# A change to a kernel

A Trainium2 kernel in raw Bass. Each change is traced through the code before it is run; then its result is given, and at the end why.

## The inputs

From the reference program:

~~~python
kernel_name = 'mk_flamingo_gated_d1_seqx_r4_1efb4c'
~~~

The reference program's inputs, by name, type and shape:

~~~text
x: float32 [8, 256, 512]
ctx_512: float32 [8, 256, 128]
g_xattn: float32 [1]
g_ffn: float32 [1]
L0_xattn_q_norm_w: float32 [512]
L0_xattn_k_norm_w: float32 [128]
L0_xattn_w_out: float32 [512, 512]
L0_ffn_A: float32 [64, 16, 512]
L0_ffn_B: float32 [64, 512, 16]
L0_ffn_W: float32 [512, 512]
L0_ffn_bias: float32 [512]
~~~

## The kernel

This version passes the check below. Parts that the changes do not touch are left out, as marked.

~~~python
import numpy as np
import concourse.bass as bass
from concourse import mybir
from contextlib import ExitStack
F32 = mybir.dt.float32
F32R = mybir.dt.float32r
BF16 = mybir.dt.bfloat16
ALU = mybir.AluOpType
ACT = mybir.ActivationFunctionType
AX = mybir.AxisListType
P = 128
BATCHES, SEQ, DIM = 8, 256, 512
TILES = SEQ // P
HEADS, KV = 16, 4
HD = DIM // HEADS
GROUP = HEADS // KV
CTX = KV * HD
CHUNKS = DIM // P
ADAPTERS, RANK, TOPK = 64, 16, 4
PER_CHUNK = P // RANK
ROUTES = ADAPTERS // PER_CHUNK
EPS = 1e-5
SCALE = HD ** -0.5
NEG = -1e30
LOWEST = -3.0e38
SHIFT_ROW = 3 * HD
CONST_COLS = {}
# ... lines 28 to 32 left out
N_CONST = _at
N_KEPT = CONST_COLS["mask"][1]
BANKS = 6
def _unit_order():
    u = []
    for v in range(4):
        u += [("A", "scores", 4 * v + k) for k in range(4)] + [("F", "vecs", v)]
    u += [("A", "maxT", 0), ("F", "ssq", 0)]
    u += [("A", "st", n) for n in range(4)]
    u += [("A", "st", n) for n in range(4, 6)] + [("F", "maskT", 0)]
    u += [("F", "spread", v) for v in range(4)] + [("A", "st", n) for n in range(6, 8)]
    u += [("-", "none", n) for n in range(4)]
    u += [("A", "pv", 0), ("A", "pv", 1)] + [("A", "st", n) for n in range(8, 12)]
    u += [("-", "none", n) for n in range(4, 6)]
    u += [("N", "qkT", 0), ("N", "qkT", 1), ("N", "qkT", 2)]
    u += [("A", "pv", 2), ("A", "pv", 3), ("F", "vsum", 0)]
    u += [("-", "none", n) for n in range(6, 9)]
    u += [("A", "proj", 0), ("A", "proj", 1), ("A", "yT", 0), ("A", "yT", 1)]
    return u
UNITS = _unit_order()
PLACE = {(kind, n): at for at, (_, kind, n) in enumerate(UNITS)}
def bank_of(kind, n):
    return PLACE[(kind, n)] % BANKS
def held_before(kind, n, here, before):
    at = PLACE[(kind, n)]
    for k in range(at - 1, -1, -1):
        if k % BANKS == at % BANKS and UNITS[k][0] in here:
            return (*UNITS[k], 0)
    for k in range(len(UNITS) - 1, -1, -1):
        if k % BANKS == at % BANKS and UNITS[k][0] in before:
            return (*UNITS[k], 1)
    return None
FIRST = ([(0, "qkT", 2, 1), (0, "qkT", 0, 5)] + [(0, "scores", k, (0, 2, 3, 4)[k]) for k in range(4)] + [(0, "qkT", 1, 1)]
# ... lines 66 to 70 left out
FIRST_BANK = {(b, kind, n): k for b, kind, n, k in FIRST}
def first_held(b, kind, n):
    at = FIRST.index((b, kind, n, FIRST_BANK[b, kind, n]))
    for k in range(at - 1, -1, -1):
        if FIRST[k][3] == FIRST[at][3]:
            return FIRST[k][:3]
    return None
def build(nc, a):
    ctx = ExitStack()
    with ctx:
        def sb(name, shape, dt=F32):
            return ctx.enter_context(nc.sbuf_tensor(name, [P, *shape], dt))
        def sem(name):
            return ctx.enter_context(nc.semaphore(name))
        arena = (nc.sbuf_base + 31) // 32 * 32
        probs0 = sb("probs0", [KV, GROUP * P])
        probs1 = sb("probs1", [KV, 2, GROUP * P])
# ... lines 88 to 103 left out
        x_res = sb("x_res", [TILES, DIM])
# ... lines 105 to 112 left out
        ident, spread_sum, pick, mask = (const[:, slice(*CONST_COLS[k])]
                                         for k in ("ident", "spread_sum", "pick", "mask"))
        ident_bf = sb("ident_bf", [P], BF16)
        expand = sb("expand", [ROUTES, P], BF16)
        ones = sb("ones", [HD])
        gated_bias = sb("gated_bias", [DIM])
        gates = sb("gates", [2])
# ... lines 120 to 137 left out
        at_stack = (nc.sbuf_base + 31) // 32 * 32
# ... lines 139 to 145 left out
        vecs = sb("vecs", [ROUTES, SEQ])
# ... lines 147 to 150 left out
        ssqT = sb("ssqT", [SEQ])
# ... lines 152 to 157 left out
        v_hi = sb("v_hi", [SEQ], F32R)
        v_lo = sb("v_lo", [SEQ], F32R)
        early = x_out[:, :, :].rearrange("p t c -> p (t c)")
        qw_b, kw_b = early[:, 0:DIM], early[:, DIM:DIM + CTX]
        trig = early[:, DIM + CTX:DIM + CTX + 2 * TILES * HD]
        cos, sin = (trig[:, k * TILES * HD:(k + 1) * TILES * HD].rearrange("p (t d) -> p t d", t=TILES)
                    for k in range(2))
        block_maxima = nc.alloc_sbuf_tensor_at("block_maxima", [P, TILES, GROUP, P], F32, offset=at_stack)
        flat_stack = q_stack[:, :, :].rearrange("p h s -> p (h s)")
        shift = flat_stack[:, TILES * DIM:2 * TILES * DIM].rearrange("p (t n q) -> p t n q", t=TILES, n=GROUP)
        ones_r = flat_stack[:, 2 * TILES * DIM:2 * TILES * DIM + P]
        banks = [ctx.enter_context(nc.psum_tensor(f"bank{k}", [P, 512], F32)) for k in range(BANKS)]
        acc = [ctx.enter_context(nc.psum_tensor(f"acc{t}", [P, 512], F32)) for t in range(TILES)]
        def bank(kind, n, b=None):
            if isinstance(b, int) and (b, kind, n) in FIRST_BANK:
                return [*banks, *acc][FIRST_BANK[b, kind, n]]
            return banks[bank_of(kind, n)]
        PER = dict(
            x_loaded=16, ctx_loaded=16, values_loaded=16, res_loaded=16, stacked0=96, stacked1=96, stacked2=96, stacked3=96, shift_stacked=32,
            x_out_free=32,
            yT_done=2, scores_done=16, vecs_done=4, ssq_done=1, maxT_done=1, normT_done=1, st_done=12,
            maskT_done=1, spread_done=4, pv_done=4, vsum_done=1, qkT_done=3, proj_done=2, acc_done=2,
            yT_hi_ready=2, vecs_ready=4, squared=4, ssqT_ready=1, minus_ready=1, exp_done=12, chosenT_ready=1,
            spread_ready=4, o_hi_ready=2, v_hi_ready=1, q_hi_ready=2, k_hi_ready=1,
            yT_lo_ready=2, maxed=32, norms_taken=1, routed=1, row_stats=2, stat_step=8, q_step=6, q_normed=2, shift_ready=1, k_step=5, q_roped=2, k_roped=1, picked=4,
            vsum_ready=1, sums_taken=2, norm_step=4, quotient_ready=2, o_lo_ready=2, v_lo_ready=1, u_hi_ready=2, q_lo_ready=2, k_lo_ready=1,
            x1_ready=2, y_step=4, rms_ready=1, var_ready=2, y_ready=2, out_ready=2, route_step=5, sum_step=2,
            biased=1, masked=8, rooted=1, y_rooted=2, u_lo_ready=2)
        ONCE = ("const_loaded", "trig_loaded", "expand_loaded", "vectors_loaded", "gates_loaded", "w_hi_done",
                *(f"w_{k}_{did}" for k in "oawb" for did in ("loaded", "high", "negated", "added", "low")), "q_tables", "k_tables", "gated", "constants", "expand_ready", "fills", "first_maxima", "first_shift", "exponents")
        S = {k: sem(k) for k in (*PER, *ONCE)}
        def wait(eng, name, batch, done=None):
            eng.wait_ge(S[name], PER[name] * batch + (PER[name] if done is None else done))
        def settled_wait(eng, name, batch, done=None):
            value = PER[name] * batch + (PER[name] if done is None else done)
            if not isinstance(batch, int):
                value = eng.compute_val(value)
                eng.wait_ge(S[name], 1)
            eng.wait_ge(S[name], value)
        def stack_queries(eng, g):
            for part, qs in enumerate((q_hi, q_lo, q_hi)):
                eng.dma_start(q_stack[part * HD:(part + 1) * HD, g * GROUP:(g + 1) * GROUP, :].bitcast(F32),
                              qs[g * HD:(g + 1) * HD].bitcast(F32)).then_inc(S[f"stacked{g}"], 16)
        def stack_keys(eng, g, name):
            for part, ks in enumerate((k_hi, k_hi, k_lo)):
                eng.dma_start(k_stack[part * HD:(part + 1) * HD, g, :].bitcast(F32),
                              ks[g * HD:(g + 1) * HD].bitcast(F32)).then_inc(S[name], 16)
        def in_pieces(w):
            return w[:, :, :].rearrange("p a b -> p (a b)").rearrange("p (c e) -> p c e", e=PIECE)
        def pieces(name):
            cs = [c for c, (of, _) in enumerate(W_PIECES) if of == name]
            return a["weights"][cs[0]:cs[-1] + 1].rearrange("c p e -> p c e")
        def load_weights(eng, name):
            eng.dma_start(in_pieces(w_in[name]), pieces(name)).then_inc(S[f"w_{name}_loaded"], 16)
        READ = {"yT": lambda n: ("yT_lo_ready", n + 1), "scores": lambda n: ("maxed", 2 * n + 2),
                "vecs": lambda n: ("vecs_ready", n + 1), "ssq": lambda n: ("norms_taken", 1),
                "maxT": lambda n: ("minus_ready", 1),
                "st": lambda n: ("exp_done", n + 1), "maskT": lambda n: ("chosenT_ready", 1),
                "spread": lambda n: ("spread_ready", n + 1),
                "pv": lambda n: (("sums_taken", "quotient_ready")[n % 2], n // 2 + 1),
                "vsum": lambda n: ("v_lo_ready", 1), "qkT": lambda n: ("k_lo_ready", 1) if n == 2 else ("q_lo_ready", n + 1),
                "proj": lambda n: ("x1_ready", n + 1)}
        AHEAD = {"A": 0, "F": -1, "N": 1}
        def heads_of(u, first=False):
            g, t, pair = (u % KV, u // (2 * KV), u // KV % 2) if first else (u // 4, u // 2 % 2, u % 2)
            return (GROUP * g + 2 * pair, GROUP * g + 2 * pair + 1), t
        def tile_of(u):
            return (u % KV, 1 if u // KV == 1 else 0, 1 if u >= KV else 0)
        def chain(eng, name, batch):
            count = [0]
            def did(ins, last=False):
                count[0] += 1
                assert count[0] <= PER[name]
                ins.then_inc(S[name], 1)
            def settle():
                wait(eng, name, batch, count[0])
            return did, settle
        def halves(ap, s):
            return ap.rearrange("p (g n s d) -> p g n s d", g=KV, s=2, d=HD // 2)[:, :, :, s, :]
        def run(eng, step):
            step(-1, "NX", "")
            step(0, "ANX", "N")
            with eng.Fori(1, BATCHES - 2) as i:
                step(i, "FANX", "AN")
            step(BATCHES - 2, "FAN", "FAN")
            step(BATCHES - 1, "FA", "FAN")
            step(BATCHES, "F", "FA")
# ... lines 245 to 259 left out
        def _(sp):
            def load_x(n):
                load_rows(n)
                load_ctx(n)
            def load_rows(n):
                sp.dma_start(x_next[:, :, :], a["x"][n].rearrange("(t p) c -> p t c", p=P)
                             ).then_inc(S["x_loaded"], 16)
            def load_ctx(n):
                sp.dma_start(ctx_next[:, :, :], a["ctx"][n].rearrange("(t p) c -> p t c", p=P)
                             ).then_inc(S["ctx_loaded"], 16)
            def load_values(b):
                sp.dma_start(values[:, :, :], a["ctx"][b].rearrange("(t p) c -> p t c", p=P)
                             ).then_inc(S["values_loaded"], 16)
            def load_res(b):
                sp.dma_start(x_res[:, :, :], a["x"][b].rearrange("(t p) c -> p t c", p=P)
                             ).then_inc(S["res_loaded"], 16)
            def step(i, here, before):
# ... lines 277 to 290 left out
                if here == "ANX":
                    wait(sp, "q_normed", 1)
                    load_rows(2)
                    wait(sp, "k_step", 1, 2)
                    load_ctx(2)
                    wait(sp, "st_done", 0)
                if "A" in here and "F" in here:
                    wait(sp, "pv_done", i - 1)
                    load_values(i)
                    if "X" in here:
                        wait(sp, "q_normed", i + 1)
                        load_rows(i + 2)
                    wait(sp, "minus_ready", i)
                    for t in range(TILES):
                        sp.dma_start(q_stack[SHIFT_ROW:SHIFT_ROW + 1, :, t * P:(t + 1) * P].bitcast(F32),
                                     minus_max[t * HEADS:(t + 1) * HEADS, :]).then_inc(S["shift_stacked"], 16)
                    wait(sp, "biased", i - 1)
                    wait(sp, "y_ready", i - 1)
                    load_res(i)
                if "X" in here and "F" in here:
                    wait(sp, "k_step", i + 1, 2)
                    load_ctx(i + 2)
                if "N" in here:
                    wait(sp, "k_lo_ready", i + 1)
                    wait(sp, "q_lo_ready", i + 1)
                    for g in range(KV):
                        stack_queries(sp, g)
                        stack_keys(sp, g, f"stacked{g}")
                if "F" in here:
                    for t in range(TILES):
                        wait(sp, "out_ready", i - 1, t + 1)
                        sp.dma_start(a["out"][i - 1][t * P:(t + 1) * P, :], x_out[:, t, :]
                                     ).then_inc(S["x_out_free"], 16)
            run(sp, step)
            wait(sp, "x_out_free", BATCHES)
        @block.tensor
        def _(pe):
            def step(i, here, before):
                def take(kind, n, implied=None, b=0):
                    if here in ("NX", "ANX"):
                        held = first_held(b, kind, n)
                        if held:
                            batch, k, m = held
                            if k == "maxT":
                                pe.wait_ge(S["minus_ready" if m else "first_shift"], 1)
                            else:
                                name, count = READ[k](m)
                                wait(pe, name, batch, count)
                        return bank(kind, n, b)
                    held = held_before(kind, n, here, before)
                    if held:
                        stage_, k, m, ago = held
                        name, count = READ[k](m)
                        if name != implied:
                            wait(pe, name, i + AHEAD[stage_] - ago, count)
                    return bank(kind, n)
                def products(out, terms, name, first=True, last=True):
                    for k, (l, r) in enumerate(terms):
                        ins = nc.tensor.matmul(out, l, r, start=(first and k == 0),
                                               stop=(last and k == len(terms) - 1), skip_group_check=True)
                    if name:
                        ins.then_inc(S[name], 1)
                f, n = i - 1, i + 1
                def y_transposed(t):
                    wait(pe, "y_ready", i, t + 1)
                    ps = take("yT", t)
                    for c in range(CHUNKS):
                        ins = nc.tensor.transpose(ps[:, c * P:(c + 1) * P], scratch[:, t, c * P:(c + 1) * P], ident)
                    ins.then_inc(S["yT_done"], 1)
                def scores(u):
                    heads, t = heads_of(u)
                    if u % GROUP == 0:
                        g = heads[0] // GROUP
                        wait(pe, f"stacked{g}", i)
                    ps = take("scores", u)
                    keys = (t + 1) * P
                    for k, h in enumerate(heads):
                        ins = nc.tensor.matmul(ps[:, k * SEQ:k * SEQ + keys],
                                               q_stack[0:SHIFT_ROW, h, t * P:(t + 1) * P],
                                               k_stack[0:SHIFT_ROW, h // GROUP, 0:keys], start=True, stop=True)
                    ins.then_inc(S["scores_done"], 1)
# ... lines 372 to 389 left out
                def first_maxima_transposed(t):
                    wait(pe, "maxed", 0, HEADS * (t + 1))
                    ps = take("maxT", t)
                    for c in range(GROUP):
                        ins = nc.tensor.transpose(ps[:, c * P:(c + 1) * P], block_maxima[:, t, c, :], ident)
                    ins.then_inc(S["maxT_done" if t else "first_maxima"], 1)
# ... lines 396 to 428 left out
                def squared_norms():
                    wait(pe, "squared", f)
                    ps = take("ssq", 0)
                    for parity in range(2):
                        for q in range(4):
                            ins = nc.tensor.matmul(ps[q * HD:(q + 1) * HD, 0:SEQ],
                                                   pick[:, parity * HD:(parity + 1) * HD],
                                                   squares[:, 2 * q + parity, :], start=(parity == 0),
                                                   stop=(parity == 1), skip_group_check=True)
                    ins.then_inc(S["ssq_done"], 1)
                def norms_transposed():
                    wait(pe, "ssqT_ready", f)
                    ps = bank("ssq", 0)[:, SEQ:]
                    for t in range(TILES):
                        ins = nc.tensor.transpose(ps[:, t * P:(t + 1) * P], ssqT[:, t * P:(t + 1) * P], ident)
                    ins.then_inc(S["normT_done"], 1)
                def maxima_transposed():
                    wait(pe, "maxed", i)
                    ps = take("maxT", 0)
                    nc.tensor.transpose(ps[0:TILES * HEADS, 0:P], maxima[:, :], ident).then_inc(S["maxT_done"], 1)
                def base(t, start, end):
                    if start == end:
                        return
                    if t == 1 and start == 0 and not A:
                        wait(pe, "out_ready", f - 1)
                    toks = slice(t * P, (t + 1) * P)
                    terms = [(y[:, c, toks], w[:, c, :]) for y, w in
                             ((yT_hi, w_hi["w"]), (yT_lo, w_hi["w"]), (yT_hi, w_lo["w"])) for c in range(CHUNKS)]
                    products(acc[t][:, :], terms[start:end], None, first=(start == 0), last=False)
                def scores_T(u):
                    if u == 0:
                        wait(pe, "shift_stacked", i)
                    ps = take("st", u)
                    g, kb, t = tile_of(u)
                    nc.tensor.matmul(ps[:, :], k_stack[0:SHIFT_ROW + 1, g, kb * P:(kb + 1) * P],
                                     q_stack[0:SHIFT_ROW + 1, g * GROUP:(g + 1) * GROUP, t * P:(t + 1) * P],
                                     start=True, stop=True).then_inc(S["st_done"], 1)
                def mask_transposed():
                    wait(pe, "routed", f)
                    ps = take("maskT", 0)[:, :].bitcast(BF16)
                    for t in range(TILES):
                        ins = nc.tensor.transpose(ps[:, t * P:(t + 1) * P], chosen[:, t, :], ident_bf[:, :])
                    ins.then_inc(S["maskT_done"], 1)
                def mask_spread(v):
                    if v == 0:
                        wait(pe, "chosenT_ready", f)
                    ps = take("spread", v)
                    for k in range(2):
                        ins = nc.tensor.matmul(ps[:, k * SEQ:(k + 1) * SEQ], expand[:, 2 * v + k, :], chosenT[:, :],
                                               start=True, stop=True)
                    ins.then_inc(S["spread_done"], 1)
                def attend(u):
                    t, with_values = u // 2, u % 2
                    if u == 0:
                        wait(pe, "values_loaded", i)
                    if not with_values:
                        wait(pe, "masked", i, 4 * (t + 1))
                        wait(pe, "exp_done", i, (4, 12)[t])
                    ps = take("pv", u)
                    for kb in range(t + 1):
                        for g in range(KV):
                            pr = probs1[:, g, kb, :] if t else probs0[:, g, :]
                            l = values[:, kb, g * HD:(g + 1) * HD] if with_values else ones[:, :]
                            ins = nc.tensor.matmul(ps[g * HD:(g + 1) * HD, :], l, pr, start=(kb == 0),
                                                   stop=(kb == t), skip_group_check=True)
                    ins.then_inc(S["pv_done"], 1)
                def chosen_sum():
                    if not A:
                        ps = take("vsum", 0)
                        for j in range(ROUTES):
                            if j % 2 == 0:
                                wait(pe, "picked", f, j // 2 + 1)
                            ins = nc.tensor.matmul(ps[:, 0:SEQ], spread_sum, vecs[:, j, :], start=(j == 0),
                                                   stop=(j == ROUTES - 1))
                        ins.then_inc(S["vsum_done"], 1)
                        return
                    wait(pe, "vsum_ready", f)
                    ps = take("vsum", 0)
                    nc.tensor.matmul(ps[:, 0:SEQ], spread_sum, ssqT[:, :], start=True, stop=True
                                     ).then_inc(S["vsum_done"], 1)
                def qk_transposed(u, n=n):
                    if u < TILES:
                        wait(pe, "q_roped", n, u + 1)
                    else:
                        wait(pe, "k_roped", n)
                    ps = take("qkT", u, None, n)
                    for c in range(CHUNKS if u < TILES else TILES):
                        src = roped[:, u, c * P:(c + 1) * P] if u < TILES else k_rope[:, c, :]
                        ins = nc.tensor.transpose(ps[:, c * P:(c + 1) * P], src, ident)
                    ins.then_inc(S["qkT_done"], 1)
                def project(t):
                    wait(pe, "o_hi_ready", i, t + 1)
                    ps = take("proj", t)
                    terms = [(o[:, t, c * P:(c + 1) * P], w[:, c, :]) for o, w in
                             ((o_hi, w_hi["o"]), (o_hi, w_lo["o"]), (o_lo, w_hi["o"])) for c in range(CHUNKS)]
                    products(ps[:, :], terms[:2 * CHUNKS], None, last=False)
                    wait(pe, "o_lo_ready", i, t + 1)
                    products(ps[:, :], terms[2 * CHUNKS:], "proj_done", first=False)
                def delta_high(t):
                    toks = slice(t * P, (t + 1) * P)
                    for k in range(2):
                        if t == 0:
                            wait(pe, "u_hi_ready", f, k + 1)
                        products(acc[t][:, :], [(u_hi[:, j, toks], w[:, j, :]) for w in (w_hi["b"], w_lo["b"])
                                                for j in range(4 * k, 4 * k + 4)], None, first=False, last=False)
                def delta_low(t):
                    toks = slice(t * P, (t + 1) * P)
                    for k in range(2):
                        if t == 0:
                            wait(pe, "u_lo_ready", f, k + 1)
                        products(acc[t][:, :], [(u_lo[:, j, toks], w_hi["b"][:, j, :])
                                                for j in range(4 * k, 4 * k + 4)], "acc_done" if k else None,
                                 first=False, last=(k == 1))
# ... lines 542 to 573 left out
                F, A, N = "F" in here, "A" in here, "N" in here
# ... lines 575 to 616 left out
                if N:
                    for u in range(3):
                        qk_transposed(u)
                if F and A:
                    base(1, 11, 12)
                if A:
                    attend(2)
                    attend(3)
                if F:
                    chosen_sum()
                    if not A:
                        base(1, 5, 12)
                if A:
                    project(0)
                    project(1)
                if F:
                    pe.wait_ge(S["w_b_low"], 4)
                    delta_high(0)
                    if A:
                        delta_high(1)
                        y_transposed(0)
                    delta_low(0)
                    if A:
                        y_transposed(1)
                    else:
                        delta_high(1)
# ... lines 643 to 645 left out
        def _(act):
            def split_hi(c):
                name, k = W_PIECES[c]
                act.wait_ge(S[f"w_{name}_loaded"], 16)
                nc.scalar.copy(w_part(w_hi, c), w_part(w_in, c)).then_inc(S[f"w_{name}_high"], 1)
            def minus_hi(c):
                name, k = W_PIECES[c]
                act.wait_ge(S[f"w_{name}_high"], k + 1)
                nc.scalar.mul(w_part(w_lo, c), w_part(w_hi, c).bitcast(F32), -1.0).then_inc(S[f"w_{name}_negated"], 1)
            def step(i, here, before):
                f, n = i - 1, i + 1
                def exponentials(u):
                    g, kb, t = tile_of(u)
                    to = probs1[:, g, kb, :] if t else probs0[:, g, :]
                    wait(act, "st_done", i, u + 1)
                    nc.scalar.activation(to, bank("st", u, i)[:, :], ACT.Exp).then_inc(S["exp_done"], 1)
                def quotient_hi(t):
                    wait(act, "quotient_ready", i, t + 1)
                    nc.scalar.copy(o_hi[:, t, :], scratch[:, 1, :]).then_inc(S["o_hi_ready"], 1)
                def high_keys(done=3):
                    wait(act, "qkT_done", n, done)
                    nc.scalar.copy(k_hi[:, :], bank("qkT", 2, n)[:, 0:SEQ]).then_inc(S["k_hi_ready"], 1)
                def high_queries(t, done):
                    wait(act, "qkT_done", n, done)
                    nc.scalar.copy(q_hi[:, :, t * P:(t + 1) * P],
                                   bank("qkT", t, n)[:, :].rearrange("p (c q) -> p c q", c=CHUNKS)
                                   ).then_inc(S["q_hi_ready"], 1)
                def high_y(t):
                    wait(act, "yT_done", i, t + 1)
                    nc.scalar.copy(yT_hi[:, :, t * P:(t + 1) * P],
                                   bank("yT", t)[:, :].rearrange("p (c q) -> p c q", c=CHUNKS)
                                   ).then_inc(S["yT_hi_ready"], 1)
                def first_minus(t):
                    act.wait_ge(S["maxT_done" if t else "first_maxima"], 1)
                    ps = bank("maxT", t, 0)[:, :].rearrange("p (n q) -> p n q", n=GROUP)
                    nc.scalar.mul(shift[:, t, :, :], ps, -1.0).then_inc(S["minus_ready" if t else "first_shift"], 1)
# ... lines 682 to 761 left out
                if "F" in here:
                    for v in range(4):
                        wait(act, "picked", f, v + 1)
                        nc.scalar.copy(spread[:, 2 * v:2 * v + 2, :],
                                       bank("spread", v)[:, :].rearrange("p (k t) -> p k t", k=2)
                                       ).then_inc(S["spread_ready"], 1)
                if "A" in here:
                    for u in range(8, 12):
# ... lines 770 to 773 left out
                    for t in range(TILES):
                        high_queries(t, t + 1)
                if "A" in here:
                    quotient_hi(0)
                if "F" in here:
                    wait(act, "vsum_done", f)
                    nc.scalar.copy(v_hi[:, :], bank("vsum", 0)[:, 0:SEQ]).then_inc(S["v_hi_ready"], 1)
                if "A" in here:
                    quotient_hi(1)
                    for t in range(TILES):
                        high_y(t)
            run(act, step)
        @block.vector
        def _(dve):
            def row_statistics(n):
                wait(dve, "x_loaded", n)
                for t in range(TILES):
                    dve.bn_stats(stats[:, t, :], x_next[:, t, :]).then_inc(S["row_stats"], 1)
            def statistics(n):
                did, settle = chain(dve, "stat_step", n)
                wait(dve, "ctx_loaded", n)
                for t in range(TILES):
                    did(dve.bn_stats(k_stats[:, t, :], ctx_next[:, t, :]))
                settled_wait(dve, "stat_step", n, 2)
                settled_wait(dve, "row_stats", n)
                for t in range(TILES):
                    did(dve.bn_aggr(aggr[:, t, :], stats[:, t, :]))
# ... lines 801 to 809 left out
            def rows_shift(n):
                wait(dve, "rooted", n)
                dve.scalar_tensor_tensor(out=row_shift[:, :], in0=aggr[:, :, 0], scalar=-1.0, in1=rms[:, 0, :],
                                         op0=ALU.mult, op1=ALU.mult).then_inc(S["shift_ready"], 1)
# ... lines 814 to 901 left out
            def route(f):
# ... lines 903 to 917 left out
                dve.tensor_scalar(chosen[:, :, :].rearrange("p t (q a) -> p t q a", q=4)[:, :, :, 0:RANK],
                                  replaced[:, :, 0:ADAPTERS].rearrange("p t (q a) -> p t q a", q=4),
                                  -1.5, None, ALU.is_lt).then_inc(S["routed"], 1)
            def choose(f, add):
                for v in range(4):
                    wait(dve, "spread_done", f, v + 1)
# ... lines 924 to 932 left out
                did(dve.tensor_tensor(vecs[:, 0:4, :], vecs[:, 0:4, :], vecs[:, 4:8, :], ALU.add))
                settle()
                did(dve.tensor_tensor(vecs[:, 0:2, :], vecs[:, 0:2, :], vecs[:, 2:4, :], ALU.add))
                settle()
                dve.tensor_tensor(ssqT[:, :], vecs[:, 0, :], vecs[:, 1, :], ALU.add).then_inc(S["vsum_ready"], 1)
            sums = scratch[:, 0, :]
            def inverse_sums(b, t):
                wait(dve, "pv_done", b, 2 * t + 1)
                if t:
                    wait(dve, "quotient_ready", b, t)
                dve.transpose(sums, bank("pv", 2 * t, b)[:, :]).then_inc(S["sums_taken"], 1)
                wait(dve, "sums_taken", b, t + 1)
                dve.reciprocal(inverse[:, :], sums.rearrange("p (k r) -> p k r", r=HD)[:, :, 0]
                               ).then_inc(S["norm_step"], 1)
                wait(dve, "norm_step", b, 2 * t + 1)
                dve.transpose(sums, inverse[:, :].unsqueeze(2).broadcast_to([P, DIM // HD, HD])
                              ).then_inc(S["norm_step"], 1)
            def quotient(b, t):
                wait(dve, "norm_step", b, 2 * t + 2)
                wait(dve, "pv_done", b, 2 * t + 2)
                if t:
                    wait(dve, "o_lo_ready", b, t)
                dve.tensor_tensor(scratch[:, 1, :], bank("pv", 2 * t + 1, b)[:, :], sums, ALU.mult
                                  ).then_inc(S["quotient_ready"], 1)
            def quotient_lo(b, t):
                wait(dve, "o_hi_ready", b, t + 1)
                dve.tensor_tensor(o_lo[:, t, :], scratch[:, 1, :], o_hi[:, t, :].bitcast(F32), ALU.subtract
                                  ).then_inc(S["o_lo_ready"], 1)
            def v_low(f):
                wait(dve, "v_hi_ready", f)
                dve.tensor_tensor(v_lo[:, :], bank("vsum", 0)[:, 0:SEQ], v_hi[:, :].bitcast(F32), ALU.subtract
                                  ).then_inc(S["v_lo_ready"], 1)
            def spread_v(k, to, of, ready):
                js = slice(4 * k, 4 * k + 4)
                dve.tensor_tensor(to[:, js, :], spread[:, js, :],
                                  of[:, :].bitcast(F32).unsqueeze(1).broadcast_to([P, 4, SEQ]), ALU.mult
                                  ).then_inc(S[ready], 1)
            def spread_low(f, k):
                if k == 0:
                    wait(dve, "v_lo_ready", f)
                spread_v(k, u_lo, v_lo, "u_lo_ready")
            def low_queries(n, t):
                cols = slice(t * P, (t + 1) * P)
                wait(dve, "q_hi_ready", n, t + 1)
                dve.tensor_tensor(q_lo[:, :, cols],
                                  bank("qkT", t, n)[:, :].rearrange("p (c q) -> p c q", c=CHUNKS),
                                  q_hi[:, :, cols].bitcast(F32), ALU.subtract).then_inc(S["q_lo_ready"], 1)
            def low_keys(n):
                wait(dve, "k_hi_ready", n)
                dve.tensor_tensor(k_lo[:, :], bank("qkT", 2, n)[:, 0:SEQ], k_hi[:, :].bitcast(F32), ALU.subtract
                                  ).then_inc(S["k_lo_ready"], 1)
            def residual(b, f=None, first=False):
                did, settle = chain(dve, "y_step", b)
                for t in range(TILES):
                    wait(dve, "proj_done", b, t + 1)
                    if t == 0:
                        wait(dve, "res_loaded", b)
                    dve.scalar_tensor_tensor(out=x_res[:, t, :], in0=bank("proj", t)[:, :], scalar=gates[:, 0:1],
                                             in1=x_res[:, t, :], op0=ALU.mult, op1=ALU.add
                                             ).then_inc(S["x1_ready"], 1)
                    wait(dve, "x1_ready", b, t + 1)
                    did(dve.bn_stats(r_stats[:, t, :], x_res[:, t, :]))
                    settled_wait(dve, "y_step", b, 2 * t + 1)
                    did(dve.bn_aggr(r_aggr[:, t, :], r_stats[:, t, :]))
                    settle()
# ... lines 998 to 1004 left out
                    dve.tensor_scalar(scratch[:, t, :], x_res[:, t, :], r_aggr[:, t, 0:1], r_rms[:, t:t + 1],
                                      ALU.subtract, ALU.mult).then_inc(S["y_ready"], 1)
            def y_low(b, t):
                wait(dve, "yT_hi_ready", b, t + 1)
                cols = slice(t * P, (t + 1) * P)
                dve.tensor_tensor(yT_lo[:, :, cols], bank("yT", t)[:, :].rearrange("p (c q) -> p c q", c=CHUNKS),
                                  yT_hi[:, :, cols].bitcast(F32), ALU.subtract).then_inc(S["yT_lo_ready"], 1)
            def result(f, t):
                wait(dve, "biased", f)
                wait(dve, "acc_done", f, t + 1)
                dve.scalar_tensor_tensor(out=x_out[:, t, :], in0=acc[t][:, :], scalar=gates[:, 1:2],
                                         in1=x_out[:, t, :], op0=ALU.mult, op1=ALU.add
                                         ).then_inc(S["out_ready"], 1)
            def step(i, here, before):
# ... lines 1019 to 1098 left out
                    dve.tensor_copy(chosenT[:, :], bank("maskT", 0)[:, :].bitcast(BF16)[:, 0:SEQ]
                                    ).then_inc(S["chosenT_ready"], 1)
                    choose(f, "A" in here)
                if "A" in here:
                    inverse_sums(i, 0)
                    quotient(i, 0)
                if "A" in here:
                    inverse_sums(i, 1)
                    quotient_lo(i, 0)
                    quotient(i, 1)
                if "A" in here:
                    quotient_lo(i, 1)
                if "F" in here:
                    wait(dve, "spread_ready", f)
                    wait(dve, "v_hi_ready", f)
                    if "A" in here:
                        wait(dve, "pv_done", i)
                    spread_v(0, u_hi, v_hi, "u_hi_ready")
                    spread_v(1, u_hi, v_hi, "u_hi_ready")
                    v_low(f)
                    if "N" in here:
                        low_keys(n)
                        low_queries(n, 0)
                        low_queries(n, 1)
                    if "A" not in here:
                        spread_low(f, 0)
# ... lines 1125 to 1138 left out
        def _(pool):
            def step(i, here, before):
                f, n = i - 1, i + 1
                def root(batch):
                    wait(pool, "rms_ready", batch)
                    flat = rms[:, :, :].rearrange("p a t -> p (a t)")
                    pool.tensor_tensor(flat, flat, minus_half[:, :], ALU.pow).then_inc(S["rooted"], 1)
# ... lines 1146 to 1148 left out
                def add_weights(name):
                    pool.wait_ge(S[f"w_{name}_negated"], {"o": 2, "a": 4, "w": 2, "b": 4}[name])
                    pool.dma_start(in_pieces(w_lo[name]), pieces(name), accum_op=ALU.add
                                   ).then_inc(S[f"w_{name}_added"], 16)
                if here == "NX":
# ... lines 1154 to 1158 left out
                    add_weights("o")
                    wait(pool, "q_roped", 0)
                    tables(pool, "k_tables", KV, kw_b, k_cos, k_sin)
                    tables(pool, "q_tables", HEADS, qw_b, q_cos, q_sin)
                    return
                if "F" in here:
                    wait(pool, "x1_ready", f)
                    wait(pool, "x_out_free", f)
                    pool.wait_ge(S["gated"], 2)
                    pool.tensor_tensor(x_out[:, :, :], x_res[:, :, :],
                                       gated_bias[:, :].unsqueeze(1).broadcast_to([P, TILES, DIM]), ALU.add
                                       ).then_inc(S["biased"], 1)
                if "A" in here:
                    for u in range(8):
# ... lines 1173 to 1175 left out
                        block_ = (probs1[:, g, 1, :] if t else probs0[:, g, :]).rearrange("p (n q) -> p n q", n=GROUP)
                        settled_wait(pool, "exp_done", i, u + 1)
                        pool.affine_select(out=block_, in_=block_, compare_op=ALU.is_ge, fill=0.0, base=0,
                                           pattern=[[0, GROUP], [1, P]], channel_multiplier=-1
                                           ).then_inc(S["masked"], 1)
                if here == "ANX":
                    add_weights("a")
                if "A" in here:
                    for t in range(TILES):
                        wait(pool, "var_ready", i, t + 1)
                        pool.tensor_tensor(r_rms[:, t:t + 1], r_rms[:, t:t + 1], minus_half[:, 0:1], ALU.pow
                                           ).then_inc(S["y_rooted"], 1)
                if "X" in here:
                    root(n + 1)
                if here == "ANX":
                    for c in range(6, 12):
                        name, k = W_PIECES[c]
                        pool.wait_ge(S[f"w_{name}_high"], k + 1)
                        pool.tensor_tensor(w_part(w_lo, c), w_part(w_in, c), w_part(w_hi, c).bitcast(F32),
                                           ALU.subtract).then_inc(S[f"w_{name}_low"], 1)
            run(pool, step)
W_PIECES = [("o", 0), ("o", 1), ("a", 0), ("a", 1), ("a", 2), ("a", 3), ("w", 0), ("w", 1),
            ("b", 0), ("b", 1), ("b", 2), ("b", 3)]
PIECE = 1024
def w_part(w, c):
    name, k = W_PIECES[c]
    return w[name][:, :, :].rearrange("p a b -> p (a b)")[:, k * PIECE:(k + 1) * PIECE]
def constants():
    t = np.zeros((P, N_CONST), np.float32)
    def put(name, value):
        t[:, slice(*CONST_COLS[name])] = np.asarray(value, np.float32).reshape(P, -1)
# ... lines 1207 to 1224 left out
def kernel(**inputs):
    import concourse.bacc as bacc
    from concourse.bass_utils import run_bass_kernel_spmd
    w_out, A, B, W = (np.asarray(inputs[k]) for k in ("L0_xattn_w_out", "L0_ffn_A", "L0_ffn_B", "L0_ffn_W"))
# ... lines 1229 to 1242 left out
    for name, value in given.items():
        value = np.ascontiguousarray(value)
        arrays[f"in_{name}"] = value
        a[name] = nc.dram_tensor(f"in_{name}", value.shape, mybir.dt.from_np(value.dtype), kind="ExternalInput").ap()
    a["out"] = nc.dram_tensor("out_0", (BATCHES, SEQ, DIM), F32, kind="ExternalOutput").ap()
# ... lines 1248 to 1251 left out
~~~

## The check

Each version is built for the chip and then run in the instruction-level simulator with its race detector on. The run must end, and the outputs must be finite and agree with the reference within bounds. A version can fail by a data race, a semaphore race, a deadlock, NaN or inf, wrong values, a read of memory that it has not written, or a refusal by the build. The simulator fills memory that was never written with NaN and refuses most reads of bytes that still belong to an earlier tile. The race detector takes semaphore waits and drains, with what follows from them, as order. Queue order serves between TensorE's matmuls and transposes, except in the row-tile case below; on another engine it does not order a compute instruction's write after an earlier compute instruction's read, whatever the distance. It also counts as data races, when nothing orders them, two engines on one PSUM bank and 32-partition quadrant, reads included; two matmuls from different row tiles of one tiling mode into one bank and quadrant; and two Pool instructions in which different Q7 cores both read or both write the same 16 partitions, the cores being counted from each operand's start partition. A wait on an engine's compute instruction covers its earlier compute instructions. Most reads of SBUF or PSUM bytes last written under another tensor's name are refused, padding included.

## Change 1, to the kernel above

~~~diff
--- before.py
+++ after.py
@@ -45,9 +45,9 @@
     u += [("A", "pv", 0), ("A", "pv", 1)] + [("A", "st", n) for n in range(8, 12)]
     u += [("-", "none", n) for n in range(4, 6)]
     u += [("N", "qkT", 0), ("N", "qkT", 1), ("N", "qkT", 2)]
-    u += [("A", "pv", 2), ("A", "pv", 3), ("F", "vsum", 0)]
+    u += [("A", "pv", 3), ("A", "pv", 2), ("A", "proj", 0)]
     u += [("-", "none", n) for n in range(6, 9)]
-    u += [("A", "proj", 0), ("A", "proj", 1), ("A", "yT", 0), ("A", "yT", 1)]
+    u += [("A", "proj", 1), ("-", "none", 9), ("A", "yT", 0), ("A", "yT", 1)]
     return u
 UNITS = _unit_order()
 PLACE = {(kind, n): at for at, (_, kind, n) in enumerate(UNITS)}
@@ -163,11 +163,14 @@
         cos, sin = (trig[:, k * TILES * HD:(k + 1) * TILES * HD].rearrange("p (t d) -> p t d", t=TILES)
                     for k in range(2))
         block_maxima = nc.alloc_sbuf_tensor_at("block_maxima", [P, TILES, GROUP, P], F32, offset=at_stack)
+        key_sums = nc.alloc_sbuf_tensor_at("key_sums", [P, KV, GROUP * P], F32, offset=at_stack)
         flat_stack = q_stack[:, :, :].rearrange("p h s -> p (h s)")
         shift = flat_stack[:, TILES * DIM:2 * TILES * DIM].rearrange("p (t n q) -> p t n q", t=TILES, n=GROUP)
         ones_r = flat_stack[:, 2 * TILES * DIM:2 * TILES * DIM + P]
         banks = [ctx.enter_context(nc.psum_tensor(f"bank{k}", [P, 512], F32)) for k in range(BANKS)]
         acc = [ctx.enter_context(nc.psum_tensor(f"acc{t}", [P, 512], F32)) for t in range(TILES)]
+        def chosen_bank():
+            return bank("qkT", 2)[:, SEQ:]
         def bank(kind, n, b=None):
             if isinstance(b, int) and (b, kind, n) in FIRST_BANK:
                 return [*banks, *acc][FIRST_BANK[b, kind, n]]
@@ -182,6 +185,7 @@
             yT_lo_ready=2, maxed=32, norms_taken=1, routed=1, row_stats=2, stat_step=8, q_step=6, q_normed=2, shift_ready=1, k_step=5, q_roped=2, k_roped=1, picked=4,
             vsum_ready=1, sums_taken=2, norm_step=4, quotient_ready=2, o_lo_ready=2, v_lo_ready=1, u_hi_ready=2, q_lo_ready=2, k_lo_ready=1,
             x1_ready=2, y_step=4, rms_ready=1, var_ready=2, y_ready=2, out_ready=2, route_step=5, sum_step=2,
+            key_summed=4,
             biased=1, masked=8, rooted=1, y_rooted=2, u_lo_ready=2)
         ONCE = ("const_loaded", "trig_loaded", "expand_loaded", "vectors_loaded", "gates_loaded", "w_hi_done",
                 *(f"w_{k}_{did}" for k in "oawb" for did in ("loaded", "high", "negated", "added", "low")), "q_tables", "k_tables", "gated", "constants", "expand_ready", "fills", "first_maxima", "first_shift", "exponents")
@@ -215,7 +219,7 @@
                 "st": lambda n: ("exp_done", n + 1), "maskT": lambda n: ("chosenT_ready", 1),
                 "spread": lambda n: ("spread_ready", n + 1),
                 "pv": lambda n: (("sums_taken", "quotient_ready")[n % 2], n // 2 + 1),
-                "vsum": lambda n: ("v_lo_ready", 1), "qkT": lambda n: ("k_lo_ready", 1) if n == 2 else ("q_lo_ready", n + 1),
+                "qkT": lambda n: ("k_lo_ready", 1) if n == 2 else ("q_lo_ready", n + 1),
                 "proj": lambda n: ("x1_ready", n + 1)}
         AHEAD = {"A": 0, "F": -1, "N": 1}
         def heads_of(u, first=False):
@@ -313,6 +317,8 @@
                 if "N" in here:
                     wait(sp, "k_lo_ready", i + 1)
                     wait(sp, "q_lo_ready", i + 1)
+                    if "F" in here:
+                        wait(sp, "pv_done", i)
                     for g in range(KV):
                         stack_queries(sp, g)
                         stack_keys(sp, g, f"stacked{g}")
@@ -477,14 +483,21 @@
                         ins = nc.tensor.matmul(ps[:, k * SEQ:(k + 1) * SEQ], expand[:, 2 * v + k, :], chosenT[:, :],
                                                start=True, stop=True)
                     ins.then_inc(S["spread_done"], 1)
-                def attend(u):
+                def attend(u, summed=False):
                     t, with_values = u // 2, u % 2
                     if u == 0:
                         wait(pe, "values_loaded", i)
-                    if not with_values:
+                    if u in (0, 3 if summed else 2):
                         wait(pe, "masked", i, 4 * (t + 1))
                         wait(pe, "exp_done", i, (4, 12)[t])
                     ps = take("pv", u)
+                    if summed and u == 2:
+                        wait(pe, "key_summed", i)
+                        for g in range(KV):
+                            ins = nc.tensor.matmul(ps[g * HD:(g + 1) * HD, :], ones[:, :], key_sums[:, g, :],
+                                                   start=True, stop=True, skip_group_check=True)
+                        ins.then_inc(S["pv_done"], 1)
+                        return
                     for kb in range(t + 1):
                         for g in range(KV):
                             pr = probs1[:, g, kb, :] if t else probs0[:, g, :]
@@ -494,17 +507,16 @@
                     ins.then_inc(S["pv_done"], 1)
                 def chosen_sum():
                     if not A:
-                        ps = take("vsum", 0)
+                        wait(pe, "spread_ready", f, 3)
                         for j in range(ROUTES):
                             if j % 2 == 0:
                                 wait(pe, "picked", f, j // 2 + 1)
-                            ins = nc.tensor.matmul(ps[:, 0:SEQ], spread_sum, vecs[:, j, :], start=(j == 0),
+                            ins = nc.tensor.matmul(chosen_bank(), spread_sum, vecs[:, j, :], start=(j == 0),
                                                    stop=(j == ROUTES - 1))
                         ins.then_inc(S["vsum_done"], 1)
                         return
                     wait(pe, "vsum_ready", f)
-                    ps = take("vsum", 0)
-                    nc.tensor.matmul(ps[:, 0:SEQ], spread_sum, ssqT[:, :], start=True, stop=True
+                    nc.tensor.matmul(chosen_bank(), spread_sum, ssqT[:, :], start=True, stop=True
                                      ).then_inc(S["vsum_done"], 1)
                 def qk_transposed(u, n=n):
                     if u < TILES:
@@ -620,19 +632,19 @@
                 if F and A:
                     base(1, 11, 12)
                 if A:
-                    attend(2)
-                    attend(3)
+                    attend(3, True)
                 if F:
                     chosen_sum()
                     if not A:
                         base(1, 5, 12)
                 if A:
                     project(0)
-                    project(1)
+                    attend(2, True)
                 if F:
                     pe.wait_ge(S["w_b_low"], 4)
                     delta_high(0)
                     if A:
+                        project(1)
                         delta_high(1)
                         y_transposed(0)
                     delta_low(0)
@@ -777,7 +789,7 @@
                     quotient_hi(0)
                 if "F" in here:
                     wait(act, "vsum_done", f)
-                    nc.scalar.copy(v_hi[:, :], bank("vsum", 0)[:, 0:SEQ]).then_inc(S["v_hi_ready"], 1)
+                    nc.scalar.copy(v_hi[:, :], chosen_bank()).then_inc(S["v_hi_ready"], 1)
                 if "A" in here:
                     quotient_hi(1)
                     for t in range(TILES):
@@ -936,8 +948,8 @@
                 settle()
                 dve.tensor_tensor(ssqT[:, :], vecs[:, 0, :], vecs[:, 1, :], ALU.add).then_inc(S["vsum_ready"], 1)
             sums = scratch[:, 0, :]
-            def inverse_sums(b, t):
-                wait(dve, "pv_done", b, 2 * t + 1)
+            def inverse_sums(b, t, summed=False):
+                wait(dve, "pv_done", b, 4 if summed and t else 2 * t + 1)
                 if t:
                     wait(dve, "quotient_ready", b, t)
                 dve.transpose(sums, bank("pv", 2 * t, b)[:, :]).then_inc(S["sums_taken"], 1)
@@ -960,7 +972,7 @@
                                   ).then_inc(S["o_lo_ready"], 1)
             def v_low(f):
                 wait(dve, "v_hi_ready", f)
-                dve.tensor_tensor(v_lo[:, :], bank("vsum", 0)[:, 0:SEQ], v_hi[:, :].bitcast(F32), ALU.subtract
+                dve.tensor_tensor(v_lo[:, :], chosen_bank(), v_hi[:, :].bitcast(F32), ALU.subtract
                                   ).then_inc(S["v_lo_ready"], 1)
             def spread_v(k, to, of, ready):
                 js = slice(4 * k, 4 * k + 4)
@@ -1102,19 +1114,20 @@
                 if "A" in here:
                     inverse_sums(i, 0)
                     quotient(i, 0)
-                if "A" in here:
-                    inverse_sums(i, 1)
                     quotient_lo(i, 0)
-                    quotient(i, 1)
-                if "A" in here:
-                    quotient_lo(i, 1)
                 if "F" in here:
                     wait(dve, "spread_ready", f)
                     wait(dve, "v_hi_ready", f)
                     if "A" in here:
-                        wait(dve, "pv_done", i)
+                        wait(dve, "pv_done", i, 3)
+                        wait(dve, "key_summed", i)
                     spread_v(0, u_hi, v_hi, "u_hi_ready")
                     spread_v(1, u_hi, v_hi, "u_hi_ready")
+                if "A" in here:
+                    inverse_sums(i, 1, True)
+                    quotient(i, 1)
+                    quotient_lo(i, 1)
+                if "F" in here:
                     v_low(f)
                     if "N" in here:
                         low_keys(n)
@@ -1180,6 +1193,13 @@
                                            ).then_inc(S["masked"], 1)
                 if here == "ANX":
                     add_weights("a")
+                if "A" in here and "F" in here:
+                    settled_wait(pool, "masked", i)
+                    settled_wait(pool, "st_done", i)
+                    for g in range(KV):
+                        settled_wait(pool, "exp_done", i, 2 * KV + g + 1)
+                        pool.tensor_tensor(key_sums[:, g, :], probs1[:, g, 0, :], probs1[:, g, 1, :], ALU.add
+                                           ).then_inc(S["key_summed"], 1)
                 if "A" in here:
                     for t in range(TILES):
                         wait(pool, "var_ready", i, t + 1)
~~~

### Trace

1. The hunks in order:
- `_unit_order`: `pv` 3, `pv` 2 and `proj` 0 take places 50 to 52, `proj` 1 takes 56, a blank takes 57. The `vsum` unit is dropped.
- New SBUF view `key_sums` at `at_stack`, [P, 4, 512] F32, 8 KiB per partition. New `chosen_bank()` gives columns 256 to 511 of the `qkT` 2 bank.
- `PER`: new `key_summed=4`.
- `READ`: the `vsum` entry goes.
- SP: with N and F present, the stacking also waits `pv_done` of batch i.
- PE `attend`: new `summed` argument. `u == 2` then multiplies `ones` by `key_sums` after `wait(pe, "key_summed", i)`.
- PE `chosen_sum`: writes `chosen_bank()`, with a `spread_ready` wait of 3 in the branch without A.
- PE order: `attend(3, True)`, `chosen_sum`, `project(0)`, `attend(2, True)`, and `project(1)` after `delta_high(0)`.
- ACT and DVE: `v_hi` and `v_lo` read `chosen_bank()`.
- DVE: `inverse_sums` waits `pv_done` 4 for t=1 when summed. The second tile's work moves after `spread_v`, with waits on `pv_done` 3 and `key_summed`.
- Pool: four adds into `key_sums`, each incrementing `key_summed`, under `if "A" in here and "F" in here`.

2. Banks. The order has 60 units, places 0 to 59, the same length as before. By place mod 6: `spread` 0 to 3 at 29 to 32 get 5, 0, 1, 2. `pv` 0 and 1 at 39 and 40 get 3, 4. `st` 8 to 11 at 41 to 44 get 5, 0, 1, 2. `qkT` 0 to 2 at 47 to 49 get 5, 0, 1. `pv` 3 gets 2, `pv` 2 gets 3, `proj` 0 gets 4, `proj` 1 gets 2, and `yT` get 4 and 5. `pv` 3 follows `st` 11 in bank 2, held by `exp_done` 12. `pv` 2 follows `pv` 0 in bank 3, held by `sums_taken` 1. `proj` 0 follows `pv` 1 in bank 4, held by `quotient_ready` 1. `proj` 1 follows `pv` 3 in bank 2, held by `quotient_ready` 2. `yT` 0 follows `proj` 0, held by `x1_ready` 1. Each predecessor's reader is named in `READ`, so the moved units close.

3. Does `pv_done` still name the right product? PE now issues `attend(3)` before `attend(2)`, so value 3 means the values product and 4 means both. `inverse_sums(i, 1, True)` waits 4, and `quotient` t=1 also waits `pv_done` 4. The Trainium skill's TensorE page states that matmuls complete in program order, so 4 covers both. This closes.

4. Are the summed operands right? `tile_of(4..7)` gives kb=1, t=1, and `tile_of(8..11)` gives kb=0, t=1. Pool waits `masked` for the whole batch, which follows the exps of u=0..7 and the masking of block 1. It then waits `exp_done` 9+g for `probs1[:, g, 0, :]`. The sum over kb before the ones product equals the old accumulated product. All operands are fp32 SBUF, which Pool may read and write, and all start at partition 0.

5. Is `key_sums` safe over the stack? Its bytes lie under `q_stack`, whose last readers in the batch are `scores_T` matmuls. Pool waits all 12 of `st_done` before the first add. The PE read uses the name `key_sums`, written by Pool just before. The next `stack_queries` waits `pv_done` i in full, so it follows the product that reads `key_sums`. Closed.

6. `chosen_bank()` is bank 1 in the loop, shared with `qkT` 2 in columns 0 to 255. Could ACT's `high_keys` still read bank 1 while PE runs `chosen_sum`? PE's `attend(3, True)` waits `exp_done` 12 just before. That covers `high_keys` only if ACT issues it before exponential 11. The ACT lines that place it are left out (770 to 773), so this stays open. The start flag there does no harm to the transposes, since nothing accumulates in columns 0 to 255. On the later side, `low_keys` follows `v_hi_ready`, which follows `vsum_done`. In the branch without A, `spread_ready` 3 covers ACT's read of `spread` 2 in bank 1.

7. Now the semaphore `key_summed`. The waits are `wait(pe, "key_summed", i)` and `wait(dve, "key_summed", i)`. By the helper the value is `PER[name] * batch + PER[name]`, thus 4i + 4. The increments are four per Pool step, only where `"A" in here and "F" in here`.
 - Step 0 is `step(0, "ANX", "N")`. It has no F, so Pool adds nothing and the value stays 0.
 - Step 1 is `FANX`: Pool adds 4, giving 4. PE and DVE require 4·1 + 4 = 8.
 - Middle step 4: 16 would be reached, 20 required.
 - Step 7, `FA`: 28 would be reached, 32 required.
 The count is short by four throughout.

8. Could step 0's four increments come from elsewhere? The name is new in this change, and every line naming it is in the diff: the `PER` entry, two waits and one increment. Unchanged hidden lines cannot name it. A shared mechanism that pads every `PER` semaphore would spoil exact counts such as `masked` (8 in step 0 by the Pool loop). Whether PE's step 0 uses its own hidden branch does not matter. If it came through the printed `attend(2, True)`, it would require 4 with 0 present and stop sooner.

9. Could another count in step 1 let the wait pass later? Pool goes on to `wait(pool, "var_ready", i, t + 1)`, which DVE signals from `residual(1)`. DVE stands at `key_summed` ≥ 8, before `spread_v`. Pool can reach step 2's adds only after `var_ready` 1. PE stands at `attend(2, True)` on the same 8. SP's stacking waits `pv_done` 8, which needs PE. So DVE and PE wait for Pool's next batch, and Pool waits for DVE. The cycle is closed.

10. Weighing: the missing four increments stop step 1 on every schedule. The bank 1 read against `chosen_sum` is possible only if the hidden ACT order leaves it open, and it would be met slightly earlier. The expected first failure is a hang in the first loop trip, with PE and DVE waiting for 8 on `key_summed` while it holds 4.

Verdict before the run: it deadlocks (chance of passing: 3 in 100).

### Result

The version failed with a data race.

~~~text
PsumBankConflict: PSUM bank conflict (core 0): PE WRITE(bank1) and the earlier Activation READ(bank1) both use PSUM bank 1, partitions 0-31, and nothing orders them: the earlier instruction is Activation instruction #81 and engine PE is only synchronized with Activation instructions through #80.
Prior Instruction I-2246 : ACT TensorCopy wait:S[qkT_done]>=R[Activation_tmp_2243] out=[dt.float32r@k_hi_58_set:[[256, 128], [1, 256]]] in=[dt.float32@bank1_set:[[512, 128], [1, 256]]]  update:S[k_hi_ready]++1
Current Instruction I-955 :  PE Matmult wait:S[vsum_ready]>=R[PE_PE_run_fori_566_i_snap_569] out=[dt.float32@bank1_set+256:[[512, 128], [1, 256]]] in=[dt.float32@ssqT_set:[[256, 128], [1, 256]], dt.float32@const_set+128:[[576, 128], [1, 128]]] start_tensor_calc=True stop_tensor_calc=True tile_size=(128, 128) tile_position=(0, 0)  update:S[vsum_done]++1
~~~

## Trying a fix

Step 6 left this open: ACT #81 copies bank1 into k_hi, while PE's chosen_sum write at bank1+256 knows ACT only through #80. With N present, chosen_sum must wait for k_hi_ready of n. Step 7's shortage of four is separate; PE and DVE waiting for batch f cures it.

~~~diff
--- before.py
+++ after.py
@@ -493,5 +493,5 @@
                     ps = take("pv", u)
                     if summed and u == 2:
-                        wait(pe, "key_summed", i)
+                        wait(pe, "key_summed", f)
                         for g in range(KV):
                             ins = nc.tensor.matmul(ps[g * HD:(g + 1) * HD, :], ones[:, :], key_sums[:, g, :],
@@ -516,4 +516,6 @@
                         ins.then_inc(S["vsum_done"], 1)
                         return
+                    if N:
+                        wait(pe, "k_hi_ready", n)
                     wait(pe, "vsum_ready", f)
                     nc.tensor.matmul(chosen_bank(), spread_sum, ssqT[:, :], start=True, stop=True
@@ -1121,5 +1123,5 @@
                     if "A" in here:
                         wait(dve, "pv_done", i, 3)
-                        wait(dve, "key_summed", i)
+                        wait(dve, "key_summed", f)
                     spread_v(0, u_hi, v_hi, "u_hi_ready")
                     spread_v(1, u_hi, v_hi, "u_hi_ready")
~~~

k_hi_ready covers the ACT read, and low_keys already follows v_low, so bank 1 closes. high_keys needs only the earlier qkT_done, so the wait likely adds no cycle. The key_summed waits become 4i: 4 in step 1 and 28 in step 7, equal to Pool's increments. Left-out parts of step 0, the placement of u_lo and the stack, and a race hidden behind the first one remain the risks; they weigh less than the closed counts. Chance of passing: 77 in 100.

The patched version gave wrong values.

~~~text
output 0 (8, 256, 512): relative error 4.898e-01 (under 2e-2 is asked for); farthest at (0, 103, 117): -7.452203750610352 for 0.09513628482818604
~~~

### A second try, on top of the first

The first data race is gone, so that cause was right; wrong values now show behind it. The farthest value is in batch 0, tile 0. The change moves proj 0 from bank 2 to 4 and proj 1 from 3 to 2 in _unit_order. In step 0 PE's take returns bank(kind, n, b), which prefers FIRST_BANK, while residual reads bank("proj", t) without b and so follows the new order. Left-out entries of FIRST likely still place the two at 2 and 3: DVE then adds old contents of bank 4 for tile 0 and, for tile 1, bank 2 holding proj 0. proj_done orders the reads, so no race is raised. A repair must make reader and writer use one placement; passing b in residual does so whatever FIRST holds, as the pv and st readers already do.

~~~diff
--- before.py
+++ after.py
@@ -1002,5 +1002,5 @@
                     if t == 0:
                         wait(dve, "res_loaded", b)
-                    dve.scalar_tensor_tensor(out=x_res[:, t, :], in0=bank("proj", t)[:, :], scalar=gates[:, 0:1],
+                    dve.scalar_tensor_tensor(out=x_res[:, t, :], in0=bank("proj", t, b)[:, :], scalar=gates[:, 0:1],
                                              in1=x_res[:, t, :], op0=ALU.mult, op1=ALU.add
                                              ).then_inc(S["x1_ready"], 1)
~~~

With b given, batch 0 reads the banks PE wrote, and later batches keep the new order. At the change to step 1, bank 3 is held by sums_taken rather than x1_ready, but scores 2 in bank 2 waits x1_ready 2 before scores 3 uses bank 3, if the left-out order is ascending. The risk is that FIRST already follows bank_of for proj; the line would then change nothing and the fault would lie elsewhere. Chance of passing: 82 in 100.

The patched version passed the check.

The last two runs differ only in `bank("proj", t, b)`, so that line cures the wrong values; which banks the left-out `FIRST` entries name stays a guess. The `k_hi_ready` and `key_summed` edits ran only together. `chosen_sum` gives up overlap with ACT's copy, and the change is kept. `high_y` and `y_low` still call `bank("yT", t)` without a batch; their places did not move. The patched version was not run on a chip.

## Why change 1 failed

The rule is in the check and the Trainium skill's PSUM page: two engines must not use one bank and quadrant together, even at disjoint columns. Before the change `vsum` had its own place, 52, in bank 4, and `take("vsum", 0)` waited for the reader of `pv` 1.

A second rule decided the values: the bank lookups of a product's writer and reader must give the same bank. Before the change, `bank_of` gave `proj` the banks that batch 0's reader needed, so the missing `b` did no harm.

On a chip, an overlap of copy and matmul in bank 1 raises `PSUM_COLLISION`, status 1004, with mostly wrong data for the reader, by the same page.

The trace in hindsight. Step 6 asked the right question but left it open, and step 10 ranked the race below the hang although it would be met earlier. No printed PE wait names `k_hi_ready`, and `chosen_sum` had lost its `take`. Of the printed PE waits, `exp_done` 12 could have covered `high_keys` only if the omitted ACT lines issued the copy before exponential 11.

Steps 7 to 9 counted correctly. PE and DVE reach those waits only after `chosen_sum` has been issued, so the race came first. The first try lowered both waits to `f`, value 4i, and neither later run hung.

Step 2 closed the moved units too early. It recounted places from `_unit_order`, but in "ANX" `take("proj", t)` looks in `FIRST_BANK` first, while `residual` called `bank("proj", t)`. The change moved that second lookup from banks 2 and 3 to 4 and 2. The first try's run gave wrong values and the patched version, which only adds `b`, passed. So the two lookups disagreed in batch 0, although the `FIRST` entries for `proj` are not printed.

To carry over. When a product moves into the free columns of a PSUM bank and loses its bank-claim wait, list every other engine's reads and writes of that bank in the quadrants the product uses, at any column, and find what orders each. When places are renumbered, compare the writer's and reader's bank lookup for the special first batch too.
